# A change to a kernel

A Trainium2 kernel in raw Bass. Each change is traced through the code before it is run; then its result is given, and at the end why.

## The kernel

This version passes the check below. Parts that the changes do not touch are left out, as marked.

~~~python
def build_block(nc, x_in, w_qkv, w_proj, b_proj, w_router, corr_bias, gate_w, up_w, down_w,
                sh_gate_w, sh_up_w, sh_down_w, cond, w_mod, out):
    import concourse.bass as bass
    from concourse import mybir
    from contextlib import ExitStack
    f32, i32, u32, bf16 = mybir.dt.float32, mybir.dt.int32, mybir.dt.uint32, mybir.dt.bfloat16
    ALU, ACT, AX = mybir.AluOpType, mybir.ActivationFunctionType, mybir.AxisListType
    P = 128
    B, N, C = x_in.shape
    T = B * N
    NT = T // P
    TB = NT // B
    GT = 4
    NG = TB // GT
    W = GT * P
    KC = C // P
    HD = 32
    NH = C // HD
    HH = NH // KC
    VE = HD + 1
    E, _, M = gate_w.shape
    M2 = 2 * M
    KD = M // 2
    SM = sh_gate_w.shape[1]
    SC = [(a, min(P, SM - a)) for a in range(0, SM, P)]
    TOPK, G, TOPG = 6, 8, 4
    EG = E // G
    NBLK = (T * TOPK - E) // P + E + 1
    NBLK += -NBLK % 4
    NCOL = E * NT + 1
    EMPTY = NCOL - 1
    LN_EPS, DIV_EPS, GUARD = 1e-5, 1e-15, 0.25
    LOW = -3.0e38
    x_v = x_in.rearrange("b (i p) c -> p (b i) c", p=P)
    out_v = out.rearrange("b (i p) c -> p (b i) c", p=P)
    ctx = ExitStack()
    with ctx:
        def sb(name, shape, dt=f32):
            return ctx.enter_context(nc.sbuf_tensor(name, shape, dt))
        def sem(name):
            return ctx.enter_context(nc.semaphore(name))
        def shared_part(region, width):
            at = [0]
            def take(n):
                a = at[0]
                at[0] += n
                assert at[0] <= width, (at[0], width)
                return region[:, a:a + n]
            return take
        h2_dram = nc.dram_tensor("h2_rows", (T, C), f32).ap()
        lists = nc.dram_tensor("pair_lists", (P * NCOL, 4), f32).ap()
        pair_rows = nc.dram_tensor("pair_rows", (T * TOPK, C), f32).ap()
# ... lines 53 to 55 left out
        EARLY = 24
# ... lines 57 to 60 left out
        X = sb("X", [P, NT, C])
# ... lines 62 to 77 left out
        iota_e = sb("iota_e", [P, E])
# ... lines 79 to 87 left out
        mapf = sb("mapf", [P, 4])
        iota_n = sb("iota_n", [P, NT])
        part = shared_part(down, 2 * E * C)
# ... lines 91 to 108 left out
        part = shared_part(gate_up[:, EARLY * KC * M2:], (E - EARLY) * KC * M2)
# ... lines 110 to 131 left out
        top_i = tmp[:, at:at + TB * 8].bitcast(u32).rearrange("p (i k) -> p i k", i=TB)
        at += TB * 8
        assert at <= KC * 6 * C
        part = shared_part(tok_buf, NT * C // 2)
        R = 4
        xg = part(R * C).rearrange("p (s c) -> p s c", s=R)
        xT = part(2 * C).rearrange("p (s k n) -> p s k n", s=2, k=KC)
        aT = part(2 * 2 * P).rearrange("p (s m n) -> p s m n", s=2, m=2)
        part = shared_part(tok_buf[:, NT * C // 2:], NT * C // 2)
        yw = part(R * C).rearrange("p (s c) -> p s c", s=R)
        act_g = part(2 * M).rearrange("p (s m) -> p s m", s=2)
        act = part(2 * M).rearrange("p (s m) -> p s m", s=2)
        map_i = part(2 * P)[0:1, :].bitcast(i32)
        more = yw.rearrange("p s c -> p (s c)")[:, 0:E * NT].rearrange("p (e n) -> p e n", e=E)
        seg = yw.rearrange("p s c -> p (s c)")[:, E * NT:(NT + 4) * E].rearrange("p (a e) -> p a e", a=4)
        tok_i = sb("tok_i", [P, R], i32)
        dest_i = sb("dest_i", [P, R], i32)
        pair_w = sb("pair_w", [P, R])
        part = shared_part(gate_up, E * KC * M2)
        ring = [part(TOPK * C).rearrange("p (k c) -> p k c", k=TOPK) for _ in range(4)]
        sums = [part(3 * C).rearrange("p (k c) -> p k c", k=3) for _ in range(2)]
        prod = [part(C) for _ in range(2)]
        banks = [ctx.enter_context(nc.psum_tensor(f"bank{i}", [P, 512], f32)) for i in range(8)]
        filled = [sem(f"bank{i}_filled") for i in range(8)]
        drained = [sem(f"bank{i}_drained") for i in range(8)]
# ... lines 157 to 159 left out
        consts = sem("constants_ready")
        pool_passed = sem("pool_passed_waits")
        dve_own, pool_own = sem("dve_own_steps"), sem("pool_own_steps")
        var_ready, rstd_ready, xn_ready, xb_ready = (sem(n) for n in ("var_ready", "rstd_ready", "xn_ready", "xb_ready"))
# ... lines 164 to 169 left out
        mapf_ready = sem("map_columns_ready")
        tok_listed, dest_listed = sem("block_tokens_ready"), sem("block_dests_ready")
        gathered = [sem(f"gathered{s}") for s in range(R)]
        scattered = [sem(f"scattered{s}") for s in range(R)]
        x_turned, xT_copied, gu_done, silu_done, act_done, act_turned, aT_copied, y_done, y_scaled = (
            sem(n) for n in ("x_turned", "xT_copied", "gate_up_done", "silu_done", "act_done", "act_turned", "aT_copied", "y_done", "y_scaled"))
# ... lines 176 to 179 left out
        def plan(key, bank):
            uses[bank] += 1
            use[key] = bank, uses[bank]
# ... lines 183 to 191 left out
        def plan_keys_values(b):
            for g in range(NG):
                for k in range(KC):
                    plan(("hT", b, g, k), k)
                for k in range(KC):
                    plan(("q", b, g, k), 2 + k)
                for i in range(GT):
                    plan(("kv", b, g * GT + i), 4 + i % 2)
            for k in range(KC):
                plan(("vk", b, k), 6 + k)
        def plan_attend(b):
            for g in range(NG):
                for k in range(KC):
                    plan(("num", b, g, k), 2)
                    plan(("den", b, g, k), 3)
                for i in range(GT):
                    plan(("proj", b, g * GT + i), 4 + i % 2)
        def plan_turn(b):
            for g in range(NG):
                for k in range(KC):
                    plan(("h2T", b, g, k), k)
            plan(("router", b), 2)
        def plan_ranks(b):
            plan(("ranks", b), 3)
        def plan_shared(b):
            for g in range(NG):
                for m in range(len(SC)):
                    plan(("sg", b, g, m), 2 * (m % 2))
                    plan(("su", b, g, m), 2 * (m % 2) + 1)
                for i in range(GT):
                    plan(("sd", b, g * GT + i), 4 + i % 2)
# ... lines 223 to 233 left out
        def of(key):
            return banks[use[key][0]]
        def fill(pe, key):
            bank, n = use[key]
            if n > 1:
                pe.wait_ge(drained[bank], n - 1)
            return banks[bank]
        def await_result(eng, key):
            bank, n = use[key]
            eng.wait_ge(filled[bank], n)
            return banks[bank]
        def full(key):
            return filled[use[key][0]]
        def free(key):
            return drained[use[key][0]]
        def await_computed(eng, key):
            eng.wait_ge(full(key), use[key][1])
        def await_read(eng, key):
            eng.wait_ge(free(key), use[key][1])
        def wait(eng, s, value):
            if not isinstance(value, int) or value > 0:
                eng.wait_ge(s, value)
        def blocks(eng, step):
            for i in range(R):
                step(i, 0, i)
            with eng.Fori(1, NBLK // R - 1) as turn:
                for c in range(R):
                    step(c, turn, c)
            for c in range(R):
                step(c, NBLK // R - 1, NBLK - R + c)
        block = ctx.enter_context(nc.Block())
        @block.sync
        def _(sp):
            sp.dma_start(c_row, cond).then_inc(ld_c, 16)
            sp.dma_start(wmod_sb, w_mod.rearrange("(k p) n -> p k n", p=P)).then_inc(ld_mod, 16)
            sp.dma_start(X[:, 0:GT, :], x_v[:, 0:GT, :]).then_inc(ld_x[0], 16)
            sp.dma_start(wqkv_raw, w_qkv.rearrange("(o p) c -> p o c", p=P)).then_inc(ld_qkv, 16)
            sp.dma_start(wproj_raw, w_proj.rearrange("(o p) c -> p o c", p=P)).then_inc(ld_proj, 16)
            sp.dma_start(bga[:, 0, :], b_proj.partition_broadcast(P)).then_inc(ld_proj, 16)
            for g in range(1, NT // GT):
                sp.dma_start(X[:, g * GT:(g + 1) * GT, :], x_v[:, g * GT:(g + 1) * GT, :]).then_inc(ld_x[g], 16)
            sp.dma_start(router[:, :, :], w_router.rearrange("(k p) e -> p k e", p=P)).then_inc(ld_route, 16)
            sp.dma_start(bias_bc[:, :], corr_bias.partition_broadcast(P)).then_inc(ld_route, 16)
            for a, w in enumerate((sh_gate_w, sh_up_w)):
                sp.dma_start(sh_gu[:, a, :, :], w.rearrange("(k p) m -> p k m", p=P)).then_inc(ld_sh, 16)
            for m, (a, n) in enumerate(SC):
                sp.dma_start(sh_dn[0:n, m, :], sh_down_w[a:a + n, :]).then_inc(ld_sh, 16)
            sp.wait_ge(consts, 7)
            sp.dma_start(lists_v, lists_sb[:, :]).then_inc(lists_clear, 16)
            def load_gate_up(e0, e1, s):
                for a, w in enumerate((gate_w, up_w)):
                    for k in range(KC):
                        sp.dma_start(gu_v[:, e0:e1, k, a * M:(a + 1) * M],
                                     w[e0:e1, k * P:(k + 1) * P, :].rearrange("e p m -> p e m")).then_inc(s, 16)
            for e in range(0, EARLY, 8):
                load_gate_up(e, e + 8, ld_early)
            for b in range(B):
                for g in range(NG):
                    sp.wait_ge(h2_ready, b * TB + (g + 1) * GT)
                    t = b * TB + g * GT
                    sp.dma_start(h2_tiles[:, t:t + GT, :], h2[:, g * GT:(g + 1) * GT, :]).then_inc(h2_stored, 16)
            sp.wait_ge(h2_stored, 16 * B * NG)
            await_computed(sp, ("h2T", B - 1, NG - 1, KC - 1))
            sp.wait_ge(recs_ready, B)
            for m in range(2):
                sp.dma_start(dn_v[0:KD, m, :].rearrange("p (e c) -> p e c", e=E),
                             down_w[:, m * KD:(m + 1) * KD, :].rearrange("e p c -> p e c")).then_inc(ld_late, 16)
            load_gate_up(EARLY, E, ld_late)
            sp.wait_ge(listed, 16 * NT * TOPK)
            sp.wait_ge(mapf_ready, 1)
            sp.dma_start(lists_sb[:, :], lists_v).then_inc(ld_lists, 16)
            for s in range(R):
                sp.wait_ge(scattered[s], 16 * NBLK // R)
            for t in range(NT):
                if t >= 4:
                    sp.wait_ge(summed, t - 3)
                sp.dma_start(ring[t % 4].rearrange("p k c -> p (k c)"), pairs_v[:, t, :]).then_inc(fetched[t % 4], 16)
                if t % 4 == 3 and t > 4:
                    sp.wait_ge(out_ready, t - 3)
                    sp.dma_start(out_v[:, t - 7:t - 3, :], X[:, t - 7:t - 3, :]).then_inc(stored, 16)
            sp.wait_ge(out_ready, NT)
            sp.dma_start(out_v[:, NT - 4:NT, :], X[:, NT - 4:NT, :]).then_inc(stored, 16)
            sp.wait_ge(stored, 16 * NT // 4)
        @block.gpsimd
        def _(pool):
            done = [0]
            def link(ins):
                done[0] += 1
                ins.then_inc(pool_own, 1)
                pool.wait_ge(pool_own, done[0])
            link(nc.gpsimd.memset(ident[:, :], 0.0))
            nc.gpsimd.affine_select(out=ident[:, :], in_=ident[:, :], compare_op=ALU.not_equal, fill=1.0,
# ... lines 326 to 330 left out
            nc.gpsimd.iota(iota_e[:, :], [[1, E]], base=0, channel_multiplier=0,
                           allow_small_or_imprecise_dtypes=True).then_inc(consts, 1)
            nc.gpsimd.iota(iota_p[:, :], [[1, 1]], base=0, channel_multiplier=1,
                           allow_small_or_imprecise_dtypes=True).then_inc(consts, 1)
            nc.gpsimd.memset(vv[:, :, :, HD:VE], 1.0).then_inc(consts, 1)
            link(nc.gpsimd.memset(lists_sb[:, :], 0.0))
            nc.gpsimd.iota(lists_sb[:, :].rearrange("p (n w) -> p n w", w=4)[:, :, 1:2], [[0, NCOL]],
                           base=T * TOPK, channel_multiplier=1,
                           allow_small_or_imprecise_dtypes=True).then_inc(consts, 1)
            link(nc.gpsimd.memset(recs[:, :, :, :], 0.0))
            nc.gpsimd.iota(recs[:, :, :, 0], [[P, NT], [0, TOPK]], base=0, channel_multiplier=1,
                           allow_small_or_imprecise_dtypes=True)
            nc.gpsimd.iota(recs[:, :, :, 1], [[P * TOPK, NT], [1, TOPK]], base=0, channel_multiplier=TOPK,
                           allow_small_or_imprecise_dtypes=True).then_inc(consts, 1)
            nc.gpsimd.memset(used[:, :], 0.0)
            nc.gpsimd.iota(iota_n[:, :], [[P, NT]], base=0, channel_multiplier=0,
                           allow_small_or_imprecise_dtypes=True).then_inc(consts, 1)
            nc.gpsimd.memset(nd, 0.0).then_inc(consts, 1)
            def power(out_ap, var_ap, n):
                link(nc.gpsimd.tensor_scalar(out_ap, var_ap, LN_EPS, None, ALU.add))
                return nc.gpsimd.tensor_tensor(out_ap, out_ap, half[:, 0:n], ALU.pow)
            pool.wait_ge(consts, 10)
            for g in range(NT // GT):
                a, z = g * GT, (g + 1) * GT
                pool.wait_ge(var_ready, z)
                power(rstd[:, a:z], mv[:, a:z, 1], GT).then_inc(rstd_ready, 1)
            pool.wait_ge(wpT_ready, 1)
            for t in range(NT):
                pool.wait_ge(xn_ready, t + 1)
                nc.gpsimd.tensor_tensor(X[:, t, :], X[:, t, :], bga[:, t // TB, :], ALU.add).then_inc(xb_ready, 1)
            def second_norm(b):
                for g in range(NG):
                    a = b * TB + g * GT
                    pool.wait_ge(var2_ready, a + GT)
                    power(rstd2[:, a:a + GT], mv2[:, a:a + GT, 1], GT).then_inc(rstd2_ready, 1)
                    for i in range(g * GT, (g + 1) * GT):
                        pool.wait_ge(xn2_ready, b * TB + i + 1)
                        link(nc.gpsimd.tensor_tensor(h2[:, i, :], h2[:, i, :], rows[:, b, 2, :], ALU.mult))
                        nc.gpsimd.tensor_tensor(h2[:, i, :], h2[:, i, :], rows[:, b, 1, :], ALU.add).then_inc(h2_ready, 1)
            def list_pairs(a, z):
                pool.wait_ge(recs_ready, a // TB + 1)
                if a == 0:
                    pool.wait_ge(lists_clear, 16)
                for t in range(a, z):
                    for k in range(TOPK):
                        nc.gpsimd.indirect_dma_start(
                            out=lists, out_offset=bass.IndirectOffsetOnAxis(ap=rows_i[:, t, k:k + 1], axis=0),
                            in_=recs[:, t, k, :], in_offset=None).then_inc(listed, 16)
            second_norm(0)
            list_pairs(0, TB // 2)
            second_norm(1)
            list_pairs(TB // 2, TB)
            list_pairs(TB, NT)
            pool.wait_ge(h2_stored, 16 * B * NG)
            await_computed(pool, ("sd", 0, TB - 1))
            def gather(s, turn):
                wait(pool, tok_listed, R * turn + s + 1)
                if not isinstance(turn, int) or turn > 0:
                    pool.wait_ge(x_turned, R * (turn - 1) + s + 1)
                pool.sem_inc(pool_passed, 1)
                nc.gpsimd.indirect_dma_start(
                    out=xg[:, s, :], out_offset=None, in_=h2_dram,
                    in_offset=bass.IndirectOffsetOnAxis(ap=tok_i[:, s:s + 1], axis=0)).then_inc(gathered[s], 16)
            for s in range(R):
                gather(s, 0)
            def step(c, turn, i):
                if not isinstance(turn, int) or turn < NBLK // R - 1:
                    gather(c, turn + 1)
                pool.wait_ge(y_scaled, R * turn + c + 1)
                pool.sem_inc(pool_passed, 1)
                nc.gpsimd.indirect_dma_start(
                    out=pair_rows, out_offset=bass.IndirectOffsetOnAxis(ap=dest_i[:, c:c + 1], axis=0),
                    in_=yw[:, c, :], in_offset=None, bounds_check=T * TOPK - 1,
                    oob_is_err=False).then_inc(scattered[c], 16)
            blocks(pool, step)
            for t in range(NT):
                pool.wait_ge(summed, t + 1)
                link(nc.gpsimd.tensor_tensor(prod[t % 2], sums[t % 2][:, 0, :], gb[:, t // TB, :], ALU.mult))
                nc.gpsimd.tensor_tensor(X[:, t, :], X[:, t, :], prod[t % 2], ALU.add).then_inc(out_ready, 1)
        @block.scalar
        def _(act_e):
            ps = await_result(act_e, ("c",))
            nc.scalar.activation(csT, ps[:, 0:KC * B].rearrange("p (k b) -> p k b", k=KC),
                                 ACT.Silu).then_inc(free(("c",)), 1)
            def keys_values(b):
                for g in range(NG):
                    n = b * NG + g
                    for k in range(KC):
                        ps = await_result(act_e, ("hT", b, g, k))
                        if n == 0 and k == 0:
                            await_read(act_e, ("modT",))
                        nc.scalar.activation(hT[:, k, :], ps[:, :], ACT.Identity, bias=modT[:, k, b:b + 1],
                                             scale=modT[:, KC + k, b:b + 1]).then_inc(free(("hT", b, g, k)), 1)
                    if b >= 1 and g == 0:
                        await_computed(act_e, ("den", b - 1, NG - 1, KC - 1))
                    for k in range(KC):
                        ps = await_result(act_e, ("q", b, g, k))
                        nc.scalar.activation(qT[:, k, g * W:(g + 1) * W], ps[:, :], ACT.Relu).then_inc(free(("q", b, g, k)), 1)
                    for i in range(GT):
                        t = b * TB + g * GT + i
                        key = ("kv", b, g * GT + i)
                        ps = await_result(act_e, key)
                        if t >= 2:
                            if (t - 2) % TB == TB - 1:
                                await_computed(act_e, ("vk", (t - 2) // TB, KC - 1))
                            else:
                                act_e.wait_ge(kv_used, t - 1 - (t - 2) // TB)
                        if t == 0:
                            act_e.wait_ge(consts, 10)
                        nc.scalar.activation(kk[:, t % 2, :], ps[:, 0:C], ACT.Relu)
                        nc.scalar.activation(vv[:, t % 2, :, 0:HD], ps[:, C:2 * C].rearrange("p (h e) -> p h e", h=NH),
                                             ACT.Copy).then_inc(free(key), 1)
            def turned(b):
                for g in range(NG):
                    for k in range(KC):
                        key = ("h2T", b, g, k)
                        ps = await_result(act_e, key)
                        nc.scalar.activation(h2T[:, b, k, g * W:(g + 1) * W], ps[:, :], ACT.Copy).then_inc(free(key), 1)
                key = ("router", b)
                ps = await_result(act_e, key)
                if b == 1:
                    act_e.wait_ge(recs_ready, 1)
                nc.scalar.activation(score, ps[:, 0:TB * E].rearrange("p (i e) -> p i e", i=TB),
                                     ACT.Sigmoid).then_inc(free(key), 1)
            def shared(b):
                for g in range(NG):
                    for m, (a, n) in enumerate(SC):
                        key = ("sg", b, g, m)
                        ps = await_result(act_e, key)
                        if (b, g) != (0, 0) and m == 0:
                            await_computed(act_e, ("sd", b, g * GT - 1) if g else ("sd", b - 1, TB - 1))
                        if (b, g, m) == (0, 0, 0):
                            act_e.wait_ge(lists_clear, 16)
                        nc.scalar.activation(sT[0:n, m, :], ps[0:n, :], ACT.Silu).then_inc(free(key), 1)
            keys_values(0)
            turned(0)
            keys_values(1)
            turned(1)
            shared(0)
            shared(1)
            def silu(c, n):
                act_e.wait_ge(gu_done, n + 1)
                if not isinstance(n, int) or n >= 2:
                    act_e.wait_ge(act_done, n - 1)
                nc.scalar.activation(act_g[:, c % 2, :], banks[1 + c % 2][:, 0:M], ACT.Silu).then_inc(silu_done, 1)
            silu(0, 0)
            def step(c, turn, i):
                n = R * turn + c
                last = isinstance(n, int) and n == NBLK - 1
                act_e.wait_ge(act_turned, n + 1)
                if not isinstance(n, int) or n >= 2:
                    act_e.wait_ge(y_done, n - 1)
                nc.scalar.activation(aT[0:KD, c % 2, :, :], banks[3][0:KD, 0:2 * P].rearrange("p (m n) -> p m n", m=2),
                                     ACT.Copy).then_inc(aT_copied, 1)
                if not last:
                    silu(c + 1, n + 1)
                act_e.wait_ge(y_done, n + 1)
                act_e.wait_ge(dest_listed, n + 1)
                if not isinstance(turn, int) or turn > 0:
                    act_e.wait_ge(scattered[c], 16 * turn)
                nc.scalar.activation(yw[:, c, :], banks[4 + c % 2][:, 0:C], ACT.Copy,
                                     scale=pair_w[:, c:c + 1]).then_inc(y_scaled, 1)
            blocks(act_e, step)
        @block.vector
        def _(dve):
            done = [0]
            def link(ins):
                done[0] += 1
                ins.then_inc(dve_own, 1)
                dve.wait_ge(dve_own, done[0])
            def link_free(ins, key):
                ins.then_inc(free(key), 1)
                await_read(dve, key)
            V = nc.vector
            await_read(dve, ("c",))
            V.tensor_copy(csB, csT.unsqueeze(3).broadcast_to([P, KC, B, P])).then_inc(cs_ready, 1)
            def first_norm(g):
                dve.wait_ge(ld_x[g], 16)
                for t in range(g * GT, (g + 1) * GT):
                    link(V.bn_stats(stats[:, t, :], X[:, t, :]))
                    V.bn_aggr(mv[:, t, :], stats[:, t, :]).then_inc(var_ready, 1)
            def normalise(g):
                dve.wait_ge(rstd_ready, g + 1)
                dve.wait_ge(var_ready, (g + 1) * GT)
                for t in range(g * GT, (g + 1) * GT):
                    V.tensor_scalar(xn[:, t, :], X[:, t, :], mv[:, t, 0:1], rstd[:, t:t + 1],
                                    ALU.subtract, ALU.mult).then_inc(xn_ready, 1)
            first_norm(0)
            for b in range(B):
                for s in range(2):
# ... lines 521 to 527 left out
                    link(V.tensor_scalar(gate, src, 0.0, 2.0, ALU.is_ge, ALU.mult))
                    V.tensor_scalar(rows[:, b, 1 + s, :], other, float(s), None, ALU.add).then_inc(free(key), 1)
                    link(V.scalar_tensor_tensor(out=gate, in0=gate, scalar=-1.0, in1=rows[:, b, 3, :],
                                                op0=ALU.add, op1=ALU.mult))
            ps = await_result(dve, ("modT",))
            link(V.tensor_copy(modT[:, 0:KC, :], ps[:, 0:KC * B].rearrange("p (k b) -> p k b", k=KC)))
            V.tensor_scalar(modT[:, KC:2 * KC, :], ps[:, KC * B:2 * KC * B].rearrange("p (k b) -> p k b", k=KC),
                            1.0, None, ALU.add).then_inc(free(("modT",)), 1)
            normalise(0)
            for g in range(2 * KC):
                key = ("wT", g)
                ps = await_result(dve, key)
                n = 3 * C // 2
                V.tensor_copy(wT[:, g // 2, (g % 2) * n:(g % 2 + 1) * n], ps[:, 0:n]).then_inc(free(key), 1)
            for g in range(1, NT // GT):
                first_norm(g)
            for k in range(KC):
                key = ("wpT", k)
                ps = await_result(dve, key)
                for b in range(B):
                    last = V.tensor_tensor(wpT[:, b, k, :], ps[:, 0:C], rows[:, b, 0, :], ALU.mult)
                last.then_inc(free(key), 1)
            dve.wait_ge(ld_proj, 32)
            link(V.tensor_tensor(bga[:, 1, :], bga[:, 0, :], rows[:, 1, 0, :], ALU.mult))
            V.tensor_tensor(bga[:, 0, :], bga[:, 0, :], rows[:, 0, 0, :], ALU.mult).then_inc(wpT_ready, 1)
            for g in range(1, NT // GT):
                normalise(g)
            def attend(b):
                for k in range(KC):
# ... lines 557 to 563 left out
                    for h in range(HH):
                        r = slice(h * HD, (h + 1) * HD)
                        V.tensor_copy(nd[r, k, 0, r], ps[r, h * VE:h * VE + HD])
                        last = V.tensor_copy(nd[r, k, 1, r], ps[r, h * VE + HD:(h + 1) * VE].broadcast_to([HD, HD]))
                    last.then_inc(free(key), 1)
                for g in range(NG):
                    for k in range(KC):
# ... lines 571 to 588 left out
                    for i in range(g * GT, (g + 1) * GT):
                        t = b * TB + i
                        V.tensor_scalar(h2[:, i, :], X[:, t, :], mv2[:, t, 0:1], rstd2[:, t:t + 1],
                                        ALU.subtract, ALU.mult).then_inc(xn2_ready, 1)
            def over(ap, shape, axis):
                return ap.unsqueeze(axis).broadcast_to(shape)
            def choose(b):
                shape = [P, TB, E]
                key = ("router", b)
                await_read(dve, key)
                if b == 0:
                    dve.wait_ge(ld_route, 32)
# ... lines 601 to 612 left out
                link(V.tensor_tensor(g_flat, g_flat, flat[1], ALU.max))
                def largest(values, n, width):
                    for i in range(TB):
                        last = V.max(top[:, i, :], values[:, i, :])
# ... lines 617 to 643 left out
            def place(b):
# ... lines 645 to 662 left out
                link(V.tensor_reduce(top_f[:, :, 0:TOPK], weighed, AX.X, ALU.add))
                V.tensor_copy(rows_i[:, b * TB:(b + 1) * TB, :], top_f[:, :, 0:TOPK]).then_inc(recs_ready, 1)
            def shared(b):
                for g in range(NG):
                    for m, (a, n) in enumerate(SC):
                        key = ("su", b, g, m)
                        ps = await_result(dve, key)
                        await_read(dve, ("sg", b, g, m))
                        V.tensor_tensor(sT[0:n, m, :], sT[0:n, m, :], ps[0:n, :], ALU.mult).then_inc(free(key), 1)
                    for i in range(g * GT, (g + 1) * GT):
                        t = b * TB + i
# ... lines 674 to 689 left out
            link(V.memset(seg[:, 2, :], 1.0))
            link(V.tensor_tensor_scan(seg[:, 1, :], seg[:, 2, :], seg[:, 0, :], 0.0, ALU.mult, ALU.add))
            link(V.tensor_tensor(seg[:, 0, :], seg[:, 1, :], seg[:, 0, :], ALU.subtract))
            link(V.tensor_scalar(seg[:, 2, :], seg[:, 1, :], iota_p[:, 0:1], None, ALU.is_le))
            link(V.tensor_reduce(mapf[:, 0:1], seg[:, 2, :], AX.X, ALU.add))
            link(V.tensor_scalar(mapf[:, 0:1], mapf[:, 0:1], float(E - 1), None, ALU.min))
            link(V.tensor_scalar(seg[:, 3, :], iota_e[:, :], mapf[:, 0:1], None, ALU.is_equal))
            link(V.scalar_tensor_tensor(out=seg[:, 0, :], in0=iota_e[:, :], scalar=float(NT), in1=seg[:, 0, :],
                                        op0=ALU.mult, op1=ALU.subtract))
            link(V.tensor_tensor(seg[:, 3, :], seg[:, 3, :], seg[:, 0, :], ALU.mult))
            link(V.tensor_reduce(mapf[:, 1:2], seg[:, 3, :], AX.X, ALU.add))
            link(V.tensor_tensor(mapf[:, 1:2], mapf[:, 1:2], iota_p[:, 0:1], ALU.add))
            link(V.tensor_tensor(mapf[:, 2:3], iota_p[:, 0:1], seg[:, 1, E - 1:E], ALU.is_ge))
            link(V.scalar_tensor_tensor(out=mapf[:, 1:2], in0=mapf[:, 2:3], scalar=2.0 * P * NT, in1=mapf[:, 1:2],
                                        op0=ALU.mult, op1=ALU.add))
            V.tensor_scalar(mapf[:, 1:2], mapf[:, 1:2], float(EMPTY), None, ALU.min).then_inc(mapf_ready, 1)
            ps = await_result(dve, ("map",))
            V.tensor_copy(map_i[0:1, :], ps[0:1, 0:2 * P]).then_inc(free(("map",)), 1)
            await_read(dve, ("map",))
            dve.wait_ge(ld_lists, 16)
            def list_column(n):
                return dve.value_load(map_i[0:1, bass.ds(P + n, 1)], min_val=0, max_val=EMPTY)
            def tokens(c, n, turn):
                col = list_column(n)
                if not isinstance(turn, int) or turn > 0:
                    dve.wait_ge(gathered[c], 16 * turn)
                V.tensor_copy(tok_i[:, c:c + 1], lists_sb[:, bass.ds(col * 4, 1)]).then_inc(tok_listed, 1)
            def dests(c, n, turn):
                col = list_column(n)
                if not isinstance(turn, int) or turn > 0:
                    dve.wait_ge(scattered[c], 16 * turn)
                V.tensor_copy(dest_i[:, c:c + 1], lists_sb[:, bass.ds(col * 4 + 1, 1)])
                V.tensor_copy(pair_w[:, c:c + 1], lists_sb[:, bass.ds(col * 4 + 2, 1)]).then_inc(dest_listed, 1)
            def copy_x(c, n):
                dve.wait_ge(x_turned, n + 1)
                if not isinstance(n, int) or n >= 2:
                    dve.wait_ge(gu_done, n - 1)
                V.tensor_copy(xT[:, c % 2], banks[0][:, 0:C].rearrange("p (k n) -> p k n", k=KC)).then_inc(xT_copied, 1)
            def multiply(c, n):
                dve.wait_ge(silu_done, n + 1)
                if not isinstance(n, int) or n >= 2:
                    dve.wait_ge(act_turned, n - 1)
                V.tensor_tensor(act[:, c % 2, :], act_g[:, c % 2, :], banks[1 + c % 2][:, M:M2], ALU.mult).then_inc(act_done, 1)
            for n in range(R):
                tokens(n, n, 0)
            dests(0, 0, 0)
            copy_x(0, 0)
            copy_x(1, 1)
            multiply(0, 0)
            def step(c, turn, i):
                n = R * turn + c
                static = isinstance(n, int)
                if not static or n + R < NBLK:
                    tokens(c, n + R, turn + 1)
                if not static or n + 1 < NBLK:
                    dests((c + 1) % R, n + 1, turn + (c + 1) // R)
                if not static or n + 2 < NBLK:
                    copy_x(c, n + 2)
                if not static or n + 1 < NBLK:
                    multiply(c + 1, n + 1)
            blocks(dve, step)
            for t in range(NT):
                dve.wait_ge(fetched[t % 4], 16 * (t // 4 + 1))
                if t >= 2:
                    dve.wait_ge(out_ready, t - 1)
                r, s = ring[t % 4], sums[t % 2]
                link(V.tensor_tensor(s, r[:, 0:3, :], r[:, 3:6, :], ALU.add))
                link(V.tensor_tensor(s[:, 0, :], s[:, 0, :], s[:, 1, :], ALU.add))
                V.tensor_tensor(s[:, 0, :], s[:, 0, :], s[:, 2, :], ALU.add).then_inc(summed, 1)
        @block.tensor
        def _(pe):
            mm = nc.tensor.matmul
            def turn(out_ap, in_ap):
                return nc.tensor.transpose(out_ap, in_ap, ident[:, :])
            pe.wait_ge(consts, 10)
            pe.wait_ge(ld_c, 16)
# ... lines 766 to 796 left out
            def drained_by(key):
                await_read(pe, key)
            def keys_values(b):
                pend = []
# ... lines 801 to 888 left out
            def ranks(b):
                pe.wait_ge(sel_ready, b + 1)
                ps = fill(pe, ("ranks", b))
                w = TB * E
                moving = sel_bf.rearrange("p i e -> p (i e)")
                mm(ps[:, 0:w], tri[:, :], moving, start=True, stop=True)
                mm(ps[:, w:2 * w], ones_bf[:, :], moving, start=True, stop=True).then_inc(full(("ranks", b)), 1)
            def shared(b):
                if b == 0:
# ... lines 898 to 925 left out
            shared(1)
            pe.wait_ge(mapf_ready, 1)
            ps = fill(pe, ("map",))
            for a in range(2):
                last = mm(ps[0:1, a * P:(a + 1) * P], mapf[:, a:a + 1], ident[:, :], start=True, stop=True)
            last.then_inc(full(("map",)), 1)
            for bank in range(8):
                pe.wait_ge(drained[bank], uses[bank])
            pe.wait_ge(ld_early, 16 * EARLY // 8 * 2 * KC)
            pe.wait_ge(ld_late, 16 * (2 + 2 * KC))
            def turn_x(s, n, turn):
                pe.wait_ge(gathered[s], 16 * (turn + 1))
                if not isinstance(n, int) or n >= 1:
                    pe.wait_ge(xT_copied, n)
                for k in range(KC):
                    last = nc.tensor.transpose(banks[0][:, k * P:(k + 1) * P], xg[:, s, k * P:(k + 1) * P], ident[:, :])
                last.then_inc(x_turned, 1)
            def gate_and_up(c, n):
                e = pe.value_load(map_i[0:1, bass.ds(n, 1)], min_val=0, max_val=E - 1)
                pe.wait_ge(xT_copied, n + 1)
                if not isinstance(n, int) or n >= 2:
                    pe.wait_ge(act_done, n - 1)
                for k in range(KC):
                    last = mm(banks[1 + c % 2][:, 0:M2], xT[:, c % 2, k, :],
                              gate_up[:, bass.ds(e * (KC * M2) + k * M2, M2)], start=k == 0, stop=k == KC - 1)
                last.then_inc(gu_done, 1)
            def turn_act(c, n):
                pe.wait_ge(act_done, n + 1)
                if not isinstance(n, int) or n >= 1:
                    pe.wait_ge(aT_copied, n)
                for m in range(2):
                    last = nc.tensor.transpose(banks[3][0:KD, m * P:(m + 1) * P], act[:, c % 2, m * KD:(m + 1) * KD], ident[:, :])
                last.then_inc(act_turned, 1)
            def down_rows(c, n):
                e = pe.value_load(map_i[0:1, bass.ds(n, 1)], min_val=0, max_val=E - 1)
                pe.wait_ge(aT_copied, n + 1)
                if not isinstance(n, int) or n >= 2:
                    pe.wait_ge(y_scaled, n - 1)
                for m in range(2):
                    last = mm(banks[4 + c % 2][:, 0:C], aT[0:KD, c % 2, m, :],
                              down[0:KD, bass.ds(e * C + m * E * C, C)], start=m == 0, stop=m == 1)
                last.then_inc(y_done, 1)
            turn_x(0, 0, 0)
            turn_x(1, 1, 0)
            gate_and_up(0, 0)
            def step(c, turn, i):
                n = R * turn + c
                static = isinstance(n, int)
                turn_act(c, n)
                if not static or n + 2 < NBLK:
                    turn_x((c + 2) % R, n + 2, turn + (c + 2) // R)
                if not static or n + 1 < NBLK:
                    gate_and_up(c + 1, n + 1)
                down_rows(c, n)
            blocks(pe, step)
_INS = ['L0_attn_x', 'L0_attn_w_qkv', 'L0_attn_w_proj', 'L0_attn_b_proj', 'L0_ffn_w_router', 'L0_ffn_corr_bias',
        'L0_ffn_gate_w', 'L0_ffn_up_w', 'L0_ffn_down_w', 'L0_ffn_sh_gate_w', 'L0_ffn_sh_up_w', 'L0_ffn_sh_down_w',
        'L0_c', 'L0_wmod']
def kernel(**inputs):
    import numpy as _np
    import concourse.bacc as _bacc
    from concourse import mybir as _mybir
    from concourse.bass_utils import run_bass_kernel_spmd as _run
    nc = _bacc.Bacc("TRN2", target_bir_lowering=False, num_devices=1)
    arrays, args = {}, []
    for name in _INS:
        a = _np.ascontiguousarray(inputs[name])
        arrays[f"in_{name}"] = a
        args.append(nc.dram_tensor(f"in_{name}", a.shape, _mybir.dt.from_np(a.dtype), kind="ExternalInput").ap())
    shape = inputs["L0_attn_x"].shape
    args.append(nc.dram_tensor("out_0", shape, _mybir.dt.float32, kind="ExternalOutput").ap())
# ... lines 997 to 1000 left out
~~~

## The check

Each version is built for the chip and then run in the instruction-level simulator with its race detector on. The run must end, and the outputs must be finite and agree with the reference within bounds. A version can fail by a data race, a semaphore race, a deadlock, NaN or inf, wrong values, a read of memory that it has not written, or a refusal by the build. The simulator fills memory that was never written with NaN and refuses most reads of bytes that still belong to an earlier tile. The race detector takes semaphore waits and drains, with what follows from them, as order. Queue order serves between TensorE's matmuls and transposes, except in the row-tile case below; on another engine it does not order a compute instruction's write after an earlier compute instruction's read, whatever the distance. It also counts as data races, when nothing orders them, two engines on one PSUM bank and 32-partition quadrant, reads included; two matmuls from different row tiles of one tiling mode into one bank and quadrant; and two Pool instructions in which different Q7 cores both read or both write the same 16 partitions, the cores being counted from each operand's start partition. A wait on an engine's compute instruction covers its earlier compute instructions. Most reads of SBUF or PSUM bytes last written under another tensor's name are refused, padding included.

## Change 1, to the kernel above

~~~diff
--- before.py
+++ after.py
@@ -26,7 +26,9 @@
     TOPK, G, TOPG = 6, 8, 4
     EG = E // G
     NBLK = (T * TOPK - E) // P + E + 1
-    NBLK += -NBLK % 4
+    TURNS = -(-NBLK // 4)
+    FEWEST = T * TOPK // P // 4 - 1
+    MAP_W = P + 8
     NCOL = E * NT + 1
     EMPTY = NCOL - 1
     LN_EPS, DIV_EPS, GUARD = 1e-5, 1e-15, 0.25
@@ -141,7 +143,7 @@
         yw = part(R * C).rearrange("p (s c) -> p s c", s=R)
         act_g = part(2 * M).rearrange("p (s m) -> p s m", s=2)
         act = part(2 * M).rearrange("p (s m) -> p s m", s=2)
-        map_i = part(2 * P)[0:1, :].bitcast(i32)
+        map_i = part(2 * MAP_W + 1)[0:1, :].bitcast(i32)
         more = yw.rearrange("p s c -> p (s c)")[:, 0:E * NT].rearrange("p (e n) -> p e n", e=E)
         seg = yw.rearrange("p s c -> p (s c)")[:, E * NT:(NT + 4) * E].rearrange("p (a e) -> p a e", a=4)
         tok_i = sb("tok_i", [P, R], i32)
@@ -253,14 +255,20 @@
         def wait(eng, s, value):
             if not isinstance(value, int) or value > 0:
                 eng.wait_ge(s, value)
+        def load_last_turn(eng):
+            return 1 + eng.value_load(map_i[0:1, 2 * MAP_W:2 * MAP_W + 1], min_val=FEWEST - 1, max_val=TURNS - 2)
+        def load_values(eng, which, section, turn):
+            _, values = nc.values_load_multi_w_load_instructions(
+                map_i[0:1, bass.ds(section * MAP_W + R * turn, 2 * R)], engines=(which,),
+                skip_runtime_bounds_check_because="the map's entries are clamped where they are made")
+            return values
         def blocks(eng, step):
-            for i in range(R):
-                step(i, 0, i)
-            with eng.Fori(1, NBLK // R - 1) as turn:
-                for c in range(R):
-                    step(c, turn, c)
-            for c in range(R):
-                step(c, NBLK // R - 1, NBLK - R + c)
+            last_turn = load_last_turn(eng)
+            step(0, False)
+            with eng.Fori(1, TURNS - 1) as turn:
+                with eng.If(turn < last_turn):
+                    step(turn, False)
+            step(last_turn, True)
         block = ctx.enter_context(nc.Block())
         @block.sync
         def _(sp):
@@ -302,8 +310,10 @@
             sp.wait_ge(listed, 16 * NT * TOPK)
             sp.wait_ge(mapf_ready, 1)
             sp.dma_start(lists_sb[:, :], lists_v).then_inc(ld_lists, 16)
+            await_read(sp, ("map",))
+            last_turn = load_last_turn(sp)
             for s in range(R):
-                sp.wait_ge(scattered[s], 16 * NBLK // R)
+                sp.wait_ge(scattered[s], 16 * last_turn + 16)
             for t in range(NT):
                 if t >= 4:
                     sp.wait_ge(summed, t - 3)
@@ -383,25 +393,31 @@
             list_pairs(TB, NT)
             pool.wait_ge(h2_stored, 16 * B * NG)
             await_computed(pool, ("sd", 0, TB - 1))
-            def gather(s, turn):
-                wait(pool, tok_listed, R * turn + s + 1)
-                if not isinstance(turn, int) or turn > 0:
-                    pool.wait_ge(x_turned, R * (turn - 1) + s + 1)
-                pool.sem_inc(pool_passed, 1)
+            await_read(pool, ("map",))
+            def fetch(s):
                 nc.gpsimd.indirect_dma_start(
                     out=xg[:, s, :], out_offset=None, in_=h2_dram,
                     in_offset=bass.IndirectOffsetOnAxis(ap=tok_i[:, s:s + 1], axis=0)).then_inc(gathered[s], 16)
             for s in range(R):
-                gather(s, 0)
-            def step(c, turn, i):
-                if not isinstance(turn, int) or turn < NBLK // R - 1:
-                    gather(c, turn + 1)
+                pool.wait_ge(tok_listed, s + 1)
+                fetch(s)
+            def gather_next(c, turn):
+                pool.wait_ge(tok_listed, R * turn + R + c + 1)
+                pool.wait_ge(x_turned, R * turn + c + 1)
+                pool.sem_inc(pool_passed, 1)
+                fetch(c)
+            def scatter(c, turn):
                 pool.wait_ge(y_scaled, R * turn + c + 1)
                 pool.sem_inc(pool_passed, 1)
                 nc.gpsimd.indirect_dma_start(
                     out=pair_rows, out_offset=bass.IndirectOffsetOnAxis(ap=dest_i[:, c:c + 1], axis=0),
                     in_=yw[:, c, :], in_offset=None, bounds_check=T * TOPK - 1,
                     oob_is_err=False).then_inc(scattered[c], 16)
+            def step(turn, last):
+                for c in range(R):
+                    if not last:
+                        gather_next(c, turn)
+                    scatter(c, turn)
             blocks(pool, step)
             for t in range(NT):
                 pool.wait_ge(summed, t + 1)
@@ -473,10 +489,13 @@
                 if not isinstance(n, int) or n >= 2:
                     act_e.wait_ge(act_done, n - 1)
                 nc.scalar.activation(act_g[:, c % 2, :], banks[1 + c % 2][:, 0:M], ACT.Silu).then_inc(silu_done, 1)
+            await_read(act_e, ("map",))
             silu(0, 0)
-            def step(c, turn, i):
+            def step(turn, last):
+                for c in range(R):
+                    block_step(c, turn, last and c == R - 1)
+            def block_step(c, turn, last):
                 n = R * turn + c
-                last = isinstance(n, int) and n == NBLK - 1
                 act_e.wait_ge(act_turned, n + 1)
                 if not isinstance(n, int) or n >= 2:
                     act_e.wait_ge(y_done, n - 1)
@@ -702,20 +721,23 @@
             link(V.tensor_tensor(mapf[:, 2:3], iota_p[:, 0:1], seg[:, 1, E - 1:E], ALU.is_ge))
             link(V.scalar_tensor_tensor(out=mapf[:, 1:2], in0=mapf[:, 2:3], scalar=2.0 * P * NT, in1=mapf[:, 1:2],
                                         op0=ALU.mult, op1=ALU.add))
-            V.tensor_scalar(mapf[:, 1:2], mapf[:, 1:2], float(EMPTY), None, ALU.min).then_inc(mapf_ready, 1)
+            link(V.tensor_scalar(mapf[:, 1:2], mapf[:, 1:2], float(EMPTY), None, ALU.min))
+            link(V.tensor_scalar(seg[:, 3, 0:TURNS], iota_e[:, 0:TURNS], float(R), None, ALU.mult))
+            link(V.tensor_scalar(seg[:, 3, 0:TURNS], seg[:, 3, 0:TURNS], seg[:, 1, E - 1:E], None, ALU.is_lt))
+            link(V.tensor_reduce(mapf[:, 2:3], seg[:, 3, 0:TURNS], AX.X, ALU.add))
+            link(V.memset(map_i, 0))
+            V.tensor_scalar(mapf[:, 2:3], mapf[:, 2:3], -2.0, None, ALU.add).then_inc(mapf_ready, 1)
+            link(V.tensor_copy(map_i[0:1, 2 * MAP_W:2 * MAP_W + 1], mapf[0:1, 2:3]))
             ps = await_result(dve, ("map",))
-            V.tensor_copy(map_i[0:1, :], ps[0:1, 0:2 * P]).then_inc(free(("map",)), 1)
+            V.tensor_copy(map_i[0:1, 0:2 * MAP_W].rearrange("p (a n) -> p a n", a=2)[:, :, 0:P],
+                          ps[0:1, 0:2 * P].rearrange("p (a n) -> p a n", a=2)).then_inc(free(("map",)), 1)
             await_read(dve, ("map",))
             dve.wait_ge(ld_lists, 16)
-            def list_column(n):
-                return dve.value_load(map_i[0:1, bass.ds(P + n, 1)], min_val=0, max_val=EMPTY)
-            def tokens(c, n, turn):
-                col = list_column(n)
+            def tokens(c, col, turn):
                 if not isinstance(turn, int) or turn > 0:
                     dve.wait_ge(gathered[c], 16 * turn)
                 V.tensor_copy(tok_i[:, c:c + 1], lists_sb[:, bass.ds(col * 4, 1)]).then_inc(tok_listed, 1)
-            def dests(c, n, turn):
-                col = list_column(n)
+            def dests(c, col, turn):
                 if not isinstance(turn, int) or turn > 0:
                     dve.wait_ge(scattered[c], 16 * turn)
                 V.tensor_copy(dest_i[:, c:c + 1], lists_sb[:, bass.ds(col * 4 + 1, 1)])
@@ -730,23 +752,26 @@
                 if not isinstance(n, int) or n >= 2:
                     dve.wait_ge(act_turned, n - 1)
                 V.tensor_tensor(act[:, c % 2, :], act_g[:, c % 2, :], banks[1 + c % 2][:, M:M2], ALU.mult).then_inc(act_done, 1)
-            for n in range(R):
-                tokens(n, n, 0)
-            dests(0, 0, 0)
+            DVE = mybir.EngineType.DVE
+            cols = load_values(dve, DVE, 1, 0)
+            for c in range(R):
+                tokens(c, cols[c], 0)
+            dests(0, cols[0], 0)
             copy_x(0, 0)
             copy_x(1, 1)
             multiply(0, 0)
-            def step(c, turn, i):
-                n = R * turn + c
-                static = isinstance(n, int)
-                if not static or n + R < NBLK:
-                    tokens(c, n + R, turn + 1)
-                if not static or n + 1 < NBLK:
-                    dests((c + 1) % R, n + 1, turn + (c + 1) // R)
-                if not static or n + 2 < NBLK:
-                    copy_x(c, n + 2)
-                if not static or n + 1 < NBLK:
-                    multiply(c + 1, n + 1)
+            def step(turn, last):
+                cols = load_values(dve, DVE, 1, turn)
+                for c in range(R):
+                    n = R * turn + c
+                    if not last:
+                        tokens(c, cols[c + R], turn + 1)
+                    if not last or c + 1 < R:
+                        dests((c + 1) % R, cols[c + 1], turn + (c + 1) // R)
+                    if not last or c + 2 < R:
+                        copy_x(c, n + 2)
+                    if not last or c + 1 < R:
+                        multiply(c + 1, n + 1)
             blocks(dve, step)
             for t in range(NT):
                 dve.wait_ge(fetched[t % 4], 16 * (t // 4 + 1))
@@ -940,8 +965,7 @@
                 for k in range(KC):
                     last = nc.tensor.transpose(banks[0][:, k * P:(k + 1) * P], xg[:, s, k * P:(k + 1) * P], ident[:, :])
                 last.then_inc(x_turned, 1)
-            def gate_and_up(c, n):
-                e = pe.value_load(map_i[0:1, bass.ds(n, 1)], min_val=0, max_val=E - 1)
+            def gate_and_up(c, n, e):
                 pe.wait_ge(xT_copied, n + 1)
                 if not isinstance(n, int) or n >= 2:
                     pe.wait_ge(act_done, n - 1)
@@ -956,8 +980,7 @@
                 for m in range(2):
                     last = nc.tensor.transpose(banks[3][0:KD, m * P:(m + 1) * P], act[:, c % 2, m * KD:(m + 1) * KD], ident[:, :])
                 last.then_inc(act_turned, 1)
-            def down_rows(c, n):
-                e = pe.value_load(map_i[0:1, bass.ds(n, 1)], min_val=0, max_val=E - 1)
+            def down_rows(c, n, e):
                 pe.wait_ge(aT_copied, n + 1)
                 if not isinstance(n, int) or n >= 2:
                     pe.wait_ge(y_scaled, n - 1)
@@ -967,16 +990,18 @@
                 last.then_inc(y_done, 1)
             turn_x(0, 0, 0)
             turn_x(1, 1, 0)
-            gate_and_up(0, 0)
-            def step(c, turn, i):
-                n = R * turn + c
-                static = isinstance(n, int)
-                turn_act(c, n)
-                if not static or n + 2 < NBLK:
-                    turn_x((c + 2) % R, n + 2, turn + (c + 2) // R)
-                if not static or n + 1 < NBLK:
-                    gate_and_up(c + 1, n + 1)
-                down_rows(c, n)
+            PE = mybir.EngineType.PE
+            gate_and_up(0, 0, load_values(pe, PE, 0, 0)[0])
+            def step(turn, last):
+                experts = load_values(pe, PE, 0, turn)
+                for c in range(R):
+                    n = R * turn + c
+                    turn_act(c, n)
+                    if not last or c + 2 < R:
+                        turn_x((c + 2) % R, n + 2, turn + (c + 2) // R)
+                    if not last or c + 1 < R:
+                        gate_and_up(c + 1, n + 1, experts[c + 1])
+                    down_rows(c, n, experts[c])
             blocks(pe, step)
 _INS = ['L0_attn_x', 'L0_attn_w_qkv', 'L0_attn_w_proj', 'L0_attn_b_proj', 'L0_ffn_w_router', 'L0_ffn_corr_bias',
         'L0_ffn_gate_w', 'L0_ffn_up_w', 'L0_ffn_down_w', 'L0_ffn_sh_gate_w', 'L0_ffn_sh_up_w', 'L0_ffn_sh_down_w',
~~~

### Trace

1. Hunks in order.
   - Constants: `NBLK` is no longer rounded up; `TURNS`, `FEWEST` and `MAP_W` are added.
   - `map_i` grows from 2·P to 2·MAP_W+1 words in the second half of `tok_buf`.
   - `load_last_turn`, `load_values` and a new `blocks` use a runtime `last_turn` and an `If`.
   - sync: waits on the map bank, loads `last_turn`, and waits `scattered[s]` ≥ 16·last_turn+16.
   - gpsimd: a map wait; `gather` is split into `fetch` and `gather_next`; `scatter` is separate. The first four gathers lose their `pool_passed` increment.
   - scalar: a map wait and a step per turn.
   - vector, map making: five additional operations around `mapf[:, 2:3]`, `seg[:, 3]`, `map_i`; a strided copy out of PSUM.
   - vector and tensor block loops: list columns and experts come from `load_values`, eight at a time.

2. Sizes. The ranks matmuls put 2·TB·E columns in one 512-column bank, so TB·E ≤ 256. `list_pairs` and `second_norm(1)` imply B = 2. TB = 8, E = 32, T = 2048 fit the printed lines, though the shapes themselves are not printed. Then the unrounded NBLK is (12288−32)//128+33 = 128, TURNS = 32, FEWEST = 96/4−1 = 23, MAP_W = 136. `iota_e[:, 0:TURNS]` and `seg[:, 3, 0:TURNS]` are then 32 wide, exactly E. The map takes 273 words against 256, a growth of 68 bytes, and the `part` assertion guards it; its slack depends on shapes not printed.

3. Is the turn count right? `seg[:, 1, E-1:E]` is the last entry of the inclusive scan, the number of used blocks; it is not overwritten after the scan. The new lines count k with 4k < total. Total 96 gives 24, minus 2 is 22, and the load's minimum is FEWEST−1 = 22. Total 127 gives 32, minus 2 is 30, and the maximum is TURNS−2 = 30. `last_turn` is 23 to 31. The Fori runs turns 1 to 30 and the `If` admits turns below `last_turn`; then `step(last_turn, True)` runs. With `last_turn` 23: turns 0, 1 to 22, 23. No turn is missed or doubled, provided the loaded value is correct.

4. Do the wide loads stay inside written bytes? Section 0 at turn 31 reads entries 124 to 131; section 1 reads 260 to 267. The copy from PSUM fills 0..127 and 136..263, and the linked `V.memset(map_i, 0)` fills the padding first. Both ranges lie inside 0..271. On the last turn only `cols[1..3]` and `experts[0..3]` are used, so padding zeros are not used as live blocks. The strided PSUM read stays in 256 columns of partition 0.

5. Could the earlier memset of `map_i` hit a former tenant of `tok_buf`? It now precedes the wait on the `map` bank. `seg` already lies in the same half and is written by VectorE before it. The waits in the left-out shared lines decide exact coverage, so no fault is charged from them.

6. Do the other engines see `map_i`? The scalar-count word is copied with `link`, and the copy that increments `free(("map",))` follows it. sync, gpsimd and scalar each have `await_read(..., ("map",))` before loading. TensorE waits every `drained[bank]` at `uses[bank]`, which includes map. VectorE has `await_read(dve, ("map",))`. All readers are behind the producer.

7. Do the block-loop counts hold? For c = 0, turn 0, gpsimd waits `tok_listed` ≥ 5 and `x_turned` ≥ 1, then refills slot 0. VectorE gives `tok_listed` 4 in the prologue and a fifth after `gathered[0]` ≥ 16. At turn 22 of 23, `gather_next` for c = 3 waits `tok_listed` ≥ 96; VectorE has issued 4 + 23·4 = 96. The last turn issues no gather. Scatters number last_turn+1 per slot, giving 16·(last_turn+1), matching sync's wait. TensorE's last turn turns blocks only for c = 0 and 1, matching `copy_x`. No wait is orphaned. The visible lines hold no waiter on `pool_passed`; any other user is in left-out lines.

8. Now the new VectorE operations next to each other, where every dependent pair needs a wait. The sequence is:
   - `link(V.tensor_scalar(mapf[:, 1:2], ... ALU.min))`: waited.
   - `link(V.tensor_scalar(seg[:, 3, 0:TURNS], iota_e...))`, then `is_lt`: both waited.
   - `link(V.tensor_reduce(mapf[:, 2:3], ...))`: waited.
   - `link(V.memset(map_i, 0))`: waited.
   - `V.tensor_scalar(mapf[:, 2:3], mapf[:, 2:3], -2.0, None, ALU.add).then_inc(mapf_ready, 1)`: not waited by VectorE.
   - `link(V.tensor_copy(map_i[0:1, 2 * MAP_W:2 * MAP_W + 1], mapf[0:1, 2:3]))`: reads what the previous instruction writes.

9. Does anything order the last two? The increment goes to `mapf_ready`, awaited in the printed code by sync and TensorE only. The `link` around the copy puts its wait after the copy, so it orders the copy against later work, not against the add. The wait belonging to the memset's `link` comes before the add. `await_result(dve, ("map",))`, which depends on `mapf_ready` through TensorE, stands after the copy. So word `mapf[0, 2]` is written and read by two consecutive VectorE instructions with nothing between.

10. Could VectorE's own flush serve as order? The Trainium skill's VectorE page states that the DRAIN after each operation does not make a same-engine read after write safe, and that a dependent read without a semaphore was measured stale. The check counts only waits and explicit drains off TensorE. The pair therefore remains unordered on every schedule. A stale value would be 24 instead of 22, giving `last_turn` 25 and mismatched work, but the race is reported before values matter.

11. Could a build refusal come first? `values_load_multi_w_load_instructions` is used without min and max; its defaults are not visible. The loaded columns feed `bass.ds(col * 4, 1)` on `lists_sb` and the experts feed weight offsets. The printed code gives no ground for a refusal. New operands are legal in kind: fp32 to int32 copies into SBUF, and one PSUM input.

12. Weighing. Loop counts, padding and cross-engine visibility close. The unordered pair on `mapf[:, 2:3]` in step 8 is certain for every schedule and is met before the block loops start. A data race on that word is expected as the first failure, with a builder refusal over the multi-load as the minor alternative.

Verdict before the run: it fails with a data race (chance of passing: 5 in 100).

### Result

The version failed with a data race.

~~~text
RaceCondition: Single-core race (core 0)
READ(mapf) without proper synchronization with prior op WRITE(mapf) which is DVE instruction #424, but this READ is only synchronized with DVE instructions through #423.
Prior Instruction I-1966 : DVE TensorScalarPtr wait:S[dve_own_steps]>=190 out=[dt.float32@mapf_set+2:[[4, 128], [1, 1]]] in=[dt.float32@mapf_set+2:[[4, 128], [1, 1]], -2] op0=AluOpType.add reverse0=False op1=AluOpType.bypass reverse1=False apply_transpose=False is_tensor_scalar_addr=False is_scalar_tensor_tensor=False is_tensor_tensor_scan=False negate_second_output=False  update:S[map_columns_ready]++1
Current Instruction I-1967 : DVE TensorCopy out=[dt.int32@tok_buf_set+4048:[[4096, 1], [1, 1]]] in=[dt.float32@mapf_set+2:[[4, 1], [1, 1]]]  update:S[dve_own_steps]++1
~~~

## Trying a fix

Steps 8 and 9 found this: I-1966, DVE #424, writes `mapf[:, 2:3]`, and the copy I-1967 reads it while ordered only through #423, the memset. A wait on `mapf_ready` is needed between them; the add already increments it. No other printed pair shows the slip.

~~~diff
--- before.py
+++ after.py
@@ -728,4 +728,5 @@
             link(V.memset(map_i, 0))
             V.tensor_scalar(mapf[:, 2:3], mapf[:, 2:3], -2.0, None, ALU.add).then_inc(mapf_ready, 1)
+            dve.wait_ge(mapf_ready, 1)
             link(V.tensor_copy(map_i[0:1, 2 * MAP_W:2 * MAP_W + 1], mapf[0:1, 2:3]))
             ps = await_result(dve, ("map",))
~~~

The copy now starts only after the add has completed. `mapf_ready` rises once and does not depend on this wait, so no deadlock arises, and the existing waiters are unaffected. The remaining risk lies in what the race hid: registers for eight loaded values, the `If` inside the loop, and the runtime `last_turn` in semaphore waits. The counts followed in steps 3 and 7 hold, so a pass is more likely than not. Chance of passing: 84 in 100.

The patched version passed the check.

The run confirms that the wait orders the copy behind the add and that no later fault shows under the check, though the patched version was not run on a chip. The patch cures the fault and gives up nothing of the change; the copy needs the add's result, so no more order than needed is added. The listed risks, eight loaded values, the `If` and the runtime `last_turn`, led to no failure.

## Why change 1 failed

The rule that decides the case is in the check's text and in the Trainium skill's VectorE page: queue order and the flush after an operation do not make a same-engine read after write safe. Before the change the last write to `mapf` was the clamp, which VectorE did not read again; TensorE read it behind its own wait on `mapf_ready`. The hazard is real on a chip. A stale count is 2 too high; for 31 or 32 turns `last_turn` becomes 32 or 33, beyond the loop's last turn of 30, so at least one turn is skipped and waits on block counts could never be met (not run).

The trace in hindsight. Steps 8 to 10 decided it. Step 1 is false: "five additional operations"; the diff adds six, namely three `tensor_scalar`, a `tensor_reduce`, a `memset` and a `tensor_copy`. Step 10 is false for its own example: "giving `last_turn` 25 and mismatched work". With 24 stale, all engines load 25 alike, and the added turns 24 and 25 hold only empty blocks; a count of 31 or 32 does the harm. Step 5 rested on left-out lines; step 11 left the multi-load's defaults open. The failing run shows that the build accepts it, and the patched version that no further fault is met under this check.

To carry over. When a value chain on VectorE is extended and its last write signals a semaphore meant for other engines, check that VectorE itself is ordered behind that write before its own next read, by a wait on that semaphore, by another wait that covers the write, or by an explicit drain; a wait attached after the reader does not order it.
